# A change to a kernel

A Trainium2 kernel in raw Bass. Each change is traced through the code before it is run; then its result is given, and at the end why.

## The kernel

This version passes the check below. Parts that the changes do not touch are left out, as marked.

~~~python
import concourse.bass as bass
from concourse import mybir
from contextlib import ExitStack
from functools import lru_cache
F32 = mybir.dt.float32
F32R = mybir.dt.float32r
BF16 = mybir.dt.bfloat16
I32 = mybir.dt.int32
ALU = mybir.AluOpType
ACT = mybir.ActivationFunctionType
AX = mybir.AxisListType
P = 128
RING = 3
BATCHES = 16
TURN = 32
GROUPS = 8
JOBS = [
    ("k", 0, -64, 0), ("normT1", 0, -64, 2), ("q", 0, -52, 1), ("v", 0, -51, 2),
    ("shift", 0, 4, 2),
    ("attQ", 0, 56, 3), ("attQ", 1, 56, 0), ("attT", 0, 60, 3), ("wo", 0, 68, 0),
    ("normT2", 0, 80, 0),
    ("gateup", 0, 85, 2), ("gateup", 1, 89, 1), ("gateup", 2, 93, 2), ("gateup", 3, 97, 1), ("gateup", 4, 101, 1), ("gateup", 5, 104, 0),
    ("down", 0, 112, 3), ("down", 1, 116, 1),
# ... lines 24 to 39 stand in the diff
def when(kind, ahead, every, parts):
    steps = {}
    for n in range(BATCHES):
        for k in range(parts):
            steps.setdefault(TURN * n + ahead + k * every + SHIFT.get((kind, n), 0), []).append((n, k))
    return steps
def due(kind, step, parts=1):
    return when(kind, LAG[kind], EVERY.get(kind, 0), parts).get(step, [])
def jobs_at(step):
    return [(kind, idx, n, bank) for kind, idx, ahead, bank in JOBS for n, _ in when(kind, ahead, 0, 1).get(step, []) if kind != "k" or n % 2 == 0]
def count(n, per, k):
# ... lines 51 to 56 stand in the diff
def steps(step):
    for i in range(FIRST, LAST + 1):
        step(i)
def build(nc, x, ctx, wqT, bq, wkT, bk, wvT, bv, woT, bo, temp, tempc, wgT, wuT, wdT, out):
    NB, NQ, C = x.shape
    NKV = ctx.shape[2]
    H = temp.shape[0]
    D = C // H
    HID = wgT.shape[1]
    CC = C // P
    QT = NQ // P
    HC = H // CC
    FC = HID // P
    VW = 2 * D
    HQ = 4
    SCALE = float(D) ** -0.5
    EPS = 1e-5
    DEQ = 1.0 / 127.0
    HG = 2
    HALF = 8
    PROBS = 6
    AG = H * QT // GROUPS
    Q_PARTS = (0, 1, 0, 2, 0, 1)
    K_PARTS = (0, 0, 1, 0, 2, 1)
    KS_ROWS = len(Q_PARTS) * D
    assert CC == 2 and QT == 2 and H * 16 == C and FC == 6 and NB == 16
    assert H == HG * GROUPS and AG * NKV <= 512 and NB == BATCHES
    es = ExitStack()
    with es:
        def sb(name, shape, dt=F32):
            return es.enter_context(nc.sbuf_tensor(name, shape, dt))
        def psum(name, shape):
            return es.enter_context(nc.psum_tensor(name, shape, F32))
        def sem(name):
            return es.enter_context(nc.semaphore(name))
        wq = sb("wq", [P, 2, CC, C], F32R)
        wk = sb("wk", [P, 2, CC, C], F32R)
        wv = sb("wv", [P, 2, CC, C], F32R)
        wo = sb("wo", [P, 2, CC, C], F32R)
        wg = sb("wg", [P, 2, CC, HID], F32R)
        wu = sb("wu", [P, 2, CC, HID], F32R)
        wd = sb("wd", [P, 2, FC, C], F32R)
        temp_row = sb("temp_row", [P, H])
        temp_col = sb("temp_col", [P, CC])
        bq_col = sb("bq_col", [P, CC])
        bk_col = sb("bk_col", [P, CC])
        bv_row = sb("bv_row", [P, C])
        bo_row = sb("bo_row", [P, C])
        ident = sb("ident", [P, P])
        wide_any = sb("wide_any", [P, 1])
        ones_col = sb("ones_col", [P, 1])
        wide_int = sb("wide_int", [1, 1], I32)
        minus_half = sb("minus_half", [P, QT])
        eps_col = sb("eps_col", [P, QT])
        zero_col = sb("zero_col", [P, QT])
        x_tok = sb("x_tok", [P, RING, QT, C])
        x_res = sb("x_res", [P, RING, QT, C])
        ctx_raw = sb("ctx_raw", [P, 2, CC, 2, NKV])
        ctxT = sb("ctxT", [P, 2, CC, 2, NKV], F32R)
        stats = sb("stats", [P, 2, QT, 6])
        meanvar = sb("meanvar", [P, 2, QT, 2])
        vareps = sb("vareps", [P, 2, QT])
        minus_mean = sb("minus_mean", [P, 2, QT])
        norm_bias = sb("norm_bias", [P, 2, QT])
        rstd = sb("rstd", [P, 2, QT])
        xn1 = sb("xn1", [P, QT, C])
        xn2 = sb("xn2", [P, QT, C])
        xn1T = sb("xn1T", [P, 2, CC, NQ], F32R)
        xn2T = sb("xn2T", [P, 2, CC, NQ], F32R)
        q3 = sb("q3", [P, 3, CC, NQ], BF16)
        k3 = sb("k3", [P, 3, CC, 2, NKV], BF16)
# ... lines 128 to 134 stand in the diff
        probs = sb("probs", [P, PROBS, HG * NQ])
        pv_T = sb("pv_T", [P, H // HQ, NQ])
        rsum = sb("rsum", [P, QT, H])
        att = sb("att", [P, QT, C])
        attT = sb("attT", [P, 2, CC, NQ], F32R)
        x1 = sb("x1", [P, RING, QT, C])
        tanh_g = sb("tanh_g", [P, 2, NQ])
        hid = sb("hid", [P, 2, NQ])
        hidT = sb("hidT", [P, 2, FC, NQ], F32R)
# ... lines 144 to 152 stand in the diff
        ps_b = psum("ps_b", [P, 512])
        ps_o = psum("ps_o", [P, HALF // HQ, NQ])
        ps_w = [psum(f"ps_w{b}", [P, 512]) for b in range(4)]
        weight_in = {k: sem(f"w{k}_in") for k in "kqvo"}
        bk_in, temp_in, bv_in, bo_in = sem("bk_in"), sem("temp_in"), sem("bv_in"), sem("bo_in")
        gate_in, up_in, down_in = sem("gate_in"), sem("up_in"), sem("down_in")
        x_in = [sem(f"x_in{r}") for r in range(RING)]
# ... lines 160 to 174 stand in the diff
        hi = {k: sem(f"{k}_hi") for k in ("shift", "normT2", "normT1", "q", "attT", "k", "ctx", "hid")}
        mid = {k: sem(f"{k}_mid") for k in ("q", "k")}
        xn1_done, xn2_done = sem("xn1_done"), sem("xn2_done")
        pv_copied = sem("pv_copied")
        exp_done, tanh_done = sem("exp_done"), sem("tanh_done")
        emptied = {k: sem(f"{k}_emptied") for k in ("shift", "normT2", "down", "gateup", "normT1", "q", "attQ", "attT", "k", "v", "wo")}
        a_max, rsum_done = sem("a_max"), sem("rsum_done")
        stats1, stats2 = sem("stats1"), sem("stats2")
        var1, var2 = sem("var1"), sem("var2")
        gated_done = sem("gated_done")
        hid_lo_last = sem("hid_lo_last")
        eps1, eps2 = sem("eps1"), sem("eps2")
        rstd1, rstd2 = sem("rstd1"), sem("rstd2")
        norm1, norm2 = sem("norm1"), sem("norm2")
        ctx_lo, hid_lo, xres_done = sem("ctx_lo"), sem("hid_lo"), sem("xres_done")
        lowest = {k: sem(f"{k}_lowest") for k in ("q", "k")}
        per_batch = {"gateup": FC, "down": QT, "attQ": QT}
        PV = H // HQ
        def job_count(kind, idx, n):
            return n // 2 + 1 if kind == "k" else count(n, per_batch.get(kind, 1), idx + 1)
        before, holder = {}, {}
# ... lines 196 to 201 left out
        def wait_hidden_lo(eng, n, f):
            if f < 0:
                n, f = n - 1, f + FC
            if f == FC - 1:
                at_least(eng, hid_lo_last, count(n, 1, 1))
            else:
                at_least(eng, hid_lo, count(n, FC - 1, f + 1))
        def per_chunk(t):
            return t.rearrange("p c b k -> p c (b k)")
        block = es.enter_context(nc.Block())
        @block.sync
        def _(sp):
            def row(v):
# ... lines 215 to 220 stand in the diff
                for b in range(2):
                    sp.dma_start(ctx_raw[:, pr % 2, :, b], ctx[n + b].rearrange("(c p) k -> p c k", p=P)).then_inc(ctx_in[pr % 2], 16)
            def load_x(n):
                at_least(sp, xn1_done, count(n - RING, 1, 1))
                sp.dma_start(x_tok[:, n % RING], x[n].rearrange("(t p) c -> p t c", p=P)).then_inc(x_in[n % RING], 16)
            load_x(0)
            load_weight("k", wkT)
            load_ctx(0)
            sp.dma_start(bk_col[:], bk).then_inc(bk_in, 16)
            sp.dma_start(temp_row[:], temp.rearrange("h a b -> (a b) h").to_broadcast([P, H])).then_inc(temp_in, 16)
# ... lines 231 to 248 stand in the diff
                    sp.dma_start(bo_row[:], row(bo).to_broadcast([P, C])).then_inc(bo_in, 16)
                for n, _ in due("load ctx", i):
                    if n > 0 and n % 2 == 0:
                        load_ctx(n)
                for n, _ in due("load x", i):
                    if n > 0:
                        load_x(n)
                for n, _ in due("shift rows", i):
                    sp.wait_ge(emptied["shift"], count(n, 1, 1))
# ... lines 258 to 279 stand in the diff
            pool.wait_ge(ident_done, 1)
            nc.gpsimd.affine_select(out=ident[:], in_=ident[:], compare_op=ALU.not_equal, fill=1.0, base=0,
                                    pattern=[[-1, P]], channel_multiplier=1).then_inc(ident_done, 1)
            nc.gpsimd.memset(minus_half[:], -0.5)
            nc.gpsimd.memset(eps_col[:], EPS)
# ... lines 285 to 310 stand in the diff
                nc.gpsimd.tensor_tensor(vareps[:, which], meanvar[:, which, :, 1], eps_col[:], ALU.add).then_inc(eps_sem, 1)
                pool.wait_ge(eps_sem, count(n, 1, 1))
                nc.gpsimd.tensor_tensor(rstd[:, which], vareps[:, which], minus_half[:], ALU.pow).then_inc(out_sem, 1)
                pool.wait_ge(out_sem, count(n, 1, 1))
                nc.gpsimd.tensor_tensor(norm_bias[:, which], minus_mean[:, which], rstd[:, which], ALU.mult).then_inc(norm_sem, 1)
            def hidden_lo(n, f):
                pool.wait_ge(hi["hid"], count(n, FC, f + 1))
                nc.gpsimd.tensor_tensor(hidT[:, 1, f], hid[:, f % 2], hidT[:, 0, f].bitcast(F32), ALU.subtract).then_inc(hid_lo, 1)
            def third(kind, n, t, rest):
                pool.wait_ge(mid[kind], job_count(kind, 0, n))
# ... lines 321 to 329 stand in the diff
                for n, _ in due("rsqrt2", i):
                    rsqrt(1, n, var2, eps2, rstd2, norm2)
                for n, _ in due("q third", i):
                    third("q", n, q3, q_rest)
                for n, _ in due("ctx lo", i):
                    if n % 2 == 0:
                        pool.wait_ge(hi["ctx"], n // 2 + 1)
                        nc.gpsimd.tensor_tensor(per_chunk(ctxT[:, 1]), per_chunk(ctx_raw[:, n // 2 % 2]), per_chunk(ctxT[:, 0]).bitcast(F32), ALU.subtract).then_inc(ctx_lo, 1)
                for n, _ in due("bias x_res", i):
                    pool.wait_ge(xres_in[n % RING], slot_count(n, 1, 1) * 16)
                    if n == 0:
                        pool.wait_ge(bo_in, 16)
                    for t in range(QT):
                        last = nc.gpsimd.tensor_tensor(x_res[:, n % RING, t], x_res[:, n % RING, t], bo_row[:], ALU.add)
                    last.then_inc(xres_done, 1)
                for n, _ in due("rsqrt1", i):
                    rsqrt(0, n, var1, eps1, rstd1, norm1)
            steps(step)
        @block.scalar
# ... lines 349 to 363 stand in the diff
                for c in range(CC):
                    last = nc.scalar.activation(t[:, 0, c], bank_of(kind, 0)[:, c * w:(c + 1) * w], ACT.Identity, bias=bias[:, c:c + 1])
                last.then_inc(hi[kind], 1)
            def middle(kind, n, t, rest):
                act.wait_ge(emptied[kind], job_count(kind, 0, n))
                nc.scalar.activation(t[:, 1], rest[:], ACT.Copy).then_inc(mid[kind], 1)
            def norm_apply(which, src, dst, n, norm_sem, done):
                act.wait_ge(norm_sem, count(n, 1, 1))
                for t in range(QT):
                    last = nc.scalar.activation(dst[:, t], src[:, t], ACT.Identity, bias=norm_bias[:, which, t:t + 1], scale=rstd[:, which, t:t + 1])
                last.then_inc(done, 1)
            def hidden_hi(n, f):
                if f == 0:
                    at_least(act, full["down"], count(n - 1, QT, QT))
                act.wait_ge(emptied["gateup"], count(n, FC, f + 1))
                nc.scalar.activation(hidT[:, 0, f], hid[:, f % 2], ACT.Copy).then_inc(hi["hid"], 1)
            def step(i):
                for n, gb in due("exp", i, GROUPS):
                    e = count(n, GROUPS, gb)
                    at_least(act, pv_done, (e - PROBS) // (GROUPS // 2) + 1)
                    act.wait_ge(b_full, count(n, GROUPS, gb + 1))
# ... lines 385 to 391 stand in the diff
                    nc.scalar.activation(pv_T[:, 2 * half:2 * half + 2], ps_o[:], ACT.Copy).then_inc(pv_copied, 1)
                for n, f in due("tanh", i, FC):
                    act.wait_ge(full["gateup"], count(n, FC, f + 1))
                    at_least(act, gated_done, count(n, FC, f - 1))
                    nc.scalar.activation(tanh_g[:, f % 2], bank_of("gateup", f)[:, 0:NQ], ACT.Tanh, scale=DEQ / 2).then_inc(tanh_done, 1)
                for n, _ in due("shift hi", i):
                    if n > 0:
                        act.wait_ge(shift_in[(n - 1) % RING], slot_count(n - 1, 1, 1) * 32)
                    act.wait_ge(full["shift"], count(n, 1, 1))
                    nc.scalar.activation(shiftT[:, 0], bank_of("shift", 0)[0:H, 0:NQ], ACT.Copy).then_inc(hi["shift"], 1)
# ... lines 402 to 408 stand in the diff
                for n, _ in due("normT1 hi", i):
                    at_least(act, full["q"], count(n - 1, 1, 1))
                    high("normT1", n, xn1T[:, 0].rearrange("p c q -> p (c q)"), bank_of("normT1", 0)[:])
                for n, _ in due("k mid", i):
                    if n % 2 == 0:
                        middle("k", n, k3, k_rest)
                for n, _ in due("q mid", i):
                    middle("q", n, q3, q_rest)
                for n, _ in due("normT2 hi", i):
                    at_least(act, full["gateup"], count(n - 1, FC, FC))
                    high("normT2", n, xn2T[:, 0].rearrange("p c q -> p (c q)"), bank_of("normT2", 0)[:])
                for n, _ in due("ctx hi", i):
                    if n % 2 == 0:
                        act.wait_ge(ctx_in[n // 2 % 2], (n // 4 + 1) * 2 * 16)
                        at_least(act, full["v"], count(n - 1, 1, 1))
                        nc.scalar.activation(per_chunk(ctxT[:, 0]), per_chunk(ctx_raw[:, n // 2 % 2]), ACT.Copy).then_inc(hi["ctx"], 1)
                for n, _ in due("norm1", i):
                    at_least(act, full["normT1"], count(n - 1, 1, 1))
                    norm_apply(0, x_tok[:, n % RING], xn1, n, norm1, xn1_done)
# ... lines 428 to 439 stand in the diff
        @block.vector
        def _(dve):
            def split_weight(k, w):
                raw = raw_w[:, "kqvo".index(k)]
                nc.vector.tensor_copy(w[:, 0], raw).then_inc(w_ready[k], 1)
                dve.wait_ge(w_ready[k], 1)
                nc.vector.tensor_tensor(w[:, 1], raw, w[:, 0].bitcast(F32), ALU.subtract).then_inc(w_ready[k], 1)
            def scale_query_weight():
# ... lines 448 to 454 left out
                nc.vector.tensor_mul(bq_col[:], bq_col[:], temp_col[:])
                dve.wait_ge(weight_in["q"], 16)
                for c in range(CC):
                    for m in range(CC):
                        part = raw_w[:, "kqvo".index("q"), c, m * P:(m + 1) * P].rearrange("p (d h) -> p d h", d=D)
                        last = nc.vector.tensor_tensor(part, part, temp_row[:, m * HC:(m + 1) * HC].unsqueeze(1).to_broadcast([P, D, HC]), ALU.mult)
# ... lines 461 to 467 left out
            def low(kind, n, dst, src, hi_part):
                dve.wait_ge(hi[kind], count(n, 1, 1))
                nc.vector.tensor_tensor(dst, src, hi_part, ALU.subtract).then_inc(emptied[kind], 1)
            def rest_of(kind, n, t, rest, w, bias):
                at_least(dve, lowest[kind], job_count(kind, 0, n) - 1)
                dve.wait_ge(hi[kind], job_count(kind, 0, n))
                for c in range(CC):
                    last = nc.vector.scalar_tensor_tensor(rest[:, c], bank_of(kind, 0)[:, c * w:(c + 1) * w], bias[:, c:c + 1],
                                                          t[:, 0, c], ALU.add, ALU.subtract)
                last.then_inc(emptied[kind], 1)
            def norm_stats(which, src, n, stats_sem):
                for t in range(QT):
                    last = nc.vector.bn_stats(stats[:, which, t], src[:, t])
                last.then_inc(stats_sem, 1)
            def norm_var(which, n, var_sem):
                for t in range(QT):
                    last = nc.vector.bn_aggr(meanvar[:, which, t], stats[:, which, t])
                last.then_inc(var_sem, 1)
            def flat(t):
                return t.rearrange("p c q -> p (c q)")
            def down(n, t):
                dve.wait_ge(full["down"], count(n, QT, t + 1))
                if t == 0:
                    at_least(dve, stored[n % RING], slot_count(n - RING, 1, 2) * 16)
                nc.vector.scalar_tensor_tensor(y[:, n % RING, t], bank_of("down", t)[:, 0:C], 0.5 * DEQ * DEQ * DEQ, x1[:, n % RING, t],
                                               ALU.mult, ALU.add).then_inc(emptied["down"], 1)
            def integer_weight_lo(k, w):
                dve.wait_ge(gint_hi, k + 1)
                flat = w[:, 1].rearrange("p c n -> p (c n)")
# ... lines 497 to 504 stand in the diff
            def step(i):
                if i == START["weight q"]:
                    scale_query_weight()
                    split_weight("q", wq)
                if i == START["weight o"]:
                    dve.wait_ge(weight_in["o"], 16)
                    split_weight("o", wo)
# ... lines 512 to 526 stand in the diff
                for n, ga in due("max", i, GROUPS):
                    if ga == 0:
                        at_least(dve, full["shift"], count(n - RING, 1, 1))
                    dve.wait_ge(a_full, count(n, GROUPS, ga + 1))
                    qt, h0 = ga * AG // H, ga * AG % H
                    nc.vector.tensor_reduce(negmax[:, n % RING, qt, h0:h0 + AG], ps_a[ga % 2][:, 0:AG * NKV].rearrange("p (h k) -> p h k", h=AG),
                                            AX.X, ALU.max, negate=True).then_inc(a_max, 1)
                for n, _ in due("k rest", i):
                    if n % 2 == 0:
                        rest_of("k", n, k3.rearrange("p a c b k -> p a c (b k)"), k_rest.rearrange("p c b k -> p c (b k)"), 2 * NKV, bk_col)
                for n, _ in due("x1", i):
                    dve.wait_ge(full["wo"], count(n, 1, 1))
                    dve.wait_ge(xres_done, count(n, 1, 1))
                    if n == 0:
                        dve.wait_ge(gint_lo, 3)
# ... lines 542 to 554 stand in the diff
                    nc.vector.tensor_tensor(hidT[:, 1, f], hid[:, f % 2], hidT[:, 0, f].bitcast(F32), ALU.subtract).then_inc(hid_lo_last, 1)
                for n, _ in due("q rest", i):
                    rest_of("q", n, q3, q_rest, NQ, bq_col)
                for n, _ in due("var1", i):
                    dve.wait_ge(stats1, count(n, 1, 1))
                    norm_var(0, n, var1)
                for n, t in due("y", i, QT):
                    down(n, t)
                for n, _ in due("normT2 lo", i):
                    low("normT2", n, flat(xn2T[:, 1]), bank_of("normT2", 0)[:], flat(xn2T[:, 0]).bitcast(F32))
                for n, _ in due("v", i):
# ... lines 566 to 568 left out
                    at_least(dve, pv_done, count(n - RING, 2, 2))
                    dve.wait_ge(full["v"], count(n, 1, 1))
                    nc.vector.tensor_tensor(v_one[n % RING][:, :, 0:D], bank_of("v", 0)[0:NKV, 0:C].rearrange("p (h d) -> p h d", d=D),
                                            bv_row[0:NKV].rearrange("p (h d) -> p h d", d=D), ALU.add).then_inc(emptied["v"], 1)
                for n, t in due("rsum", i, QT):
                    o = bank_of("attQ", t)[:].rearrange("p (h v) -> p h v", v=VW)
                    dve.wait_ge(full["attQ"], count(n, QT, t + 1))
                    nc.vector.reciprocal(rsum[:, t], o[:, :, D]).then_inc(rsum_done, 1)
                for n, _ in due("att", i):
                    at_least(dve, full["attT"], count(n - 1, 1, 1))
                    for t in range(QT):
                        o = bank_of("attQ", t)[:].rearrange("p (h v) -> p h v", v=VW)
                        dve.wait_ge(rsum_done, count(n, QT, t + 1))
                        nc.vector.tensor_tensor(att[:, t].rearrange("p (h d) -> p h d", d=D), o[:, :, 0:D],
                                                rsum[:, t].unsqueeze(2).to_broadcast([P, H, D]), ALU.mult).then_inc(emptied["attQ"], 1)
                for n, f in due("gate", i, FC):
                    ps = bank_of("gateup", f)
                    wait_hidden_lo(dve, n, f - 2)
                    dve.wait_ge(tanh_done, count(n, FC, f + 1))
                    nc.vector.scalar_tensor_tensor(hid[:, f % 2], tanh_g[:, f % 2], 1.0, ps[:, 0:NQ], ALU.add, ALU.mult).then_inc(gated_done, 1)
                for n, f in due("hid", i, FC):
                    ps = bank_of("gateup", f)
                    dve.wait_ge(gated_done, count(n, FC, f + 1))
                    nc.vector.tensor_tensor(hid[:, f % 2], hid[:, f % 2], ps[:, NQ:2 * NQ], ALU.mult).then_inc(emptied["gateup"], 1)
                for n, _ in due("shift lo", i):
                    low("shift", n, shiftT[:, 1], bank_of("shift", 0)[0:H, 0:NQ], shiftT[:, 0])
                for n, _ in due("normT1 lo", i):
                    low("normT1", n, flat(xn1T[:, 1]), bank_of("normT1", 0)[:], flat(xn1T[:, 0]).bitcast(F32))
                for n, _ in due("attT lo", i):
# ... lines 598 to 600 left out
        def _(pe):
            PARTS = [(0, 0), (1, 0), (0, 1)]
            pe.wait_ge(ident_done, 2)
# ... lines 604 to 607 left out
            def pair(sums):
                for k in range(len(sums[0])):
                    for one in sums:
                        dst, lhsT, rhs = one[k]
                        last = nc.tensor.matmul(dst, lhsT, rhs, start=(k == 0 and one is sums[0]), stop=(k == len(one) - 1), skip_group_check=True)
                return last
            def add(terms, start=False, stop=False):
# ... lines 615 to 625 left out
            def job(kind, idx, n, ps):
# ... lines 627 to 636 left out
                elif kind == "attT":
                    pe.wait_ge(emptied["attQ"], count(n, QT, QT))
                    last = transposes(ps, att)
                elif kind == "attQ":
                    if idx == 0:
                        pe.wait_ge(pv_copied, count(n, 2, 2))
                    for k in range(PV):
                        last = nc.tensor.transpose(ps[:, k * P:(k + 1) * P], pv_T[:, k, idx * P:(idx + 1) * P], ident[:])
                elif kind == "q":
                    if n == 0:
                        pe.wait_ge(w_ready["q"], 2)
                    pe.wait_ge(emptied["normT1"], count(n, 1, 1))
                    last = pair([[(ps[:, m * NQ:(m + 1) * NQ], wq[:, a, c, m * P:(m + 1) * P], xn1T[:, b, c]) for a, b in PARTS for c in range(CC)] for m in range(CC)])
                elif kind == "k":
# ... lines 651 to 653 left out
                    for m in range(CC):
                        last = product(ps[:, m * 2 * NKV:(m + 1) * 2 * NKV],
                                       [(wk[:, a, c, m * P:(m + 1) * P], ctxT[:, b, c].rearrange("p b k -> p (b k)")) for a, b in PARTS for c in range(CC)])
                elif kind == "v":
                    if n == 0:
                        pe.wait_ge(w_ready["v"], 2)
                    last = product(ps[0:NKV, 0:C], [(ctxT[:, a, c, n % 2], wv[:, b, c]) for a, b in PARTS for c in range(CC)])
                elif kind == "wo":
                    if n == 0:
                        pe.wait_ge(w_ready["o"], 2)
                    pe.wait_ge(emptied["attT"], count(n, 1, 1))
                    last = pair([[(ps[:, t * C:(t + 1) * C], attT[:, a, c, t * P:(t + 1) * P], wo[:, b, c]) for a, b in PARTS for c in range(CC)] for t in range(QT)])
                elif kind == "gateup":
                    if idx == 0:
                        pe.wait_ge(emptied["normT2"], count(n, 1, 1))
                    def terms(parts, c):
                        return [(ps[:, k * NQ:(k + 1) * NQ], w[:, a, c, idx * P:(idx + 1) * P], xn2T[:, b, c]) for a, b in parts for k, w in enumerate((wg, wu))]
                    add(terms([(0, 0)], 0), start=True)
                    add_if_wide(terms([(1, 0)], 0) + terms([(1, 0)], 1))
                    last = add(terms([(0, 0)], 1) + terms([(0, 1)], 0) + terms([(0, 1)], 1), stop=True)
                elif kind == "down":
                    def terms(parts, f):
                        return [(ps[:, 0:C], hidT[:, a, f, idx * P:(idx + 1) * P], wd[:, b, f]) for a, b in parts]
                    for f in range(FC):
                        if idx == 0:
                            wait_hidden_lo(pe, n, f)
                        if f == FC - 1:
                            add_if_wide([term for c in range(FC) for term in terms([(0, 1)], c)])
# ... lines 682 to 712 stand in the diff
                    if before[kind, idx, n]:
                        pe.wait_ge(emptied[before[kind, idx, n][0]], job_count(*before[kind, idx, n]))
                    job(kind, idx, n, ps_w[bank])
                for n, half in due("pv", i, 2):
                    pe.wait_ge(exp_done, count(n, GROUPS, (half + 1) * GROUPS // 2))
                    if half == 0:
                        pe.wait_ge(emptied["v"], count(n, 1, 1))
                    if half == 0 and n == 0:
                        pe.wait_ge(wide_set, 1)
                    at_least(pe, pv_copied, count(n, 2, half))
                    for k in range(HALF):
                        h = half * HALF + k
                        last = nc.tensor.matmul(ps_o[k % HQ * VW:(k % HQ + 1) * VW, k // HQ], v_one[n % RING][:, h],
                                                probs[0:NKV, count(n, GROUPS, h // HG) % PROBS, h % HG * NQ:(h % HG + 1) * NQ], start=True, stop=True)
                    last.then_inc(pv_done, 1)
            steps(step)
_ORDER = ["x", "ctx", "wqT", "bq", "wkT", "bk", "wvT", "bv", "woT", "bo", "temp", "tempc", "wgT", "wuT", "wdT"]
def kernel(**inputs):
# ... lines 731 to 738 left out
    def chunks(v):
# ... lines 740 to 742 left out
    data = {
        "x": a["x"], "ctx": a["ctx_1024"].transpose(0, 2, 1),
        "wqT": by_depth(a["Wq"].T), "bq": chunks(a["bq"]), "wkT": by_depth(a["Wk"].T), "bk": chunks(a["bk"]), "wvT": head_order(a["Wv"]).T, "bv": head_order(a["bv"]),
        "woT": head_order(a["Wo"].T), "bo": a["bo"], "temp": a["temperature"],
        "tempc": chunks(np.repeat(a["temperature"], d)),
        "wgT": a["w_gate"].T, "wuT": a["w_up"].T, "wdT": a["w_down"].T,
    }
    data = {k: np.ascontiguousarray(v) for k, v in data.items()}
# ... lines 751 to 756 left out
~~~

## The check

Each version is built for the chip and then run in the instruction-level simulator with its race detector on. The run must end, and the outputs must be finite and agree with the reference within bounds. A version can fail by a data race, a semaphore race, a deadlock, NaN or inf, wrong values, a read of memory that it has not written, or a refusal by the build. The simulator fills memory that was never written with NaN and refuses most reads of bytes that still belong to an earlier tile. The race detector takes semaphore waits and drains, with what follows from them, as order. Queue order serves between TensorE's matmuls and transposes, except in the row-tile case below; on another engine it does not order a compute instruction's write after an earlier compute instruction's read, whatever the distance. It also counts as data races, when nothing orders them, two engines on one PSUM bank and 32-partition quadrant, reads included; two matmuls from different row tiles of one tiling mode into one bank and quadrant; and two Pool instructions in which different Q7 cores both read or both write the same 16 partitions, the cores being counted from each operand's start partition. A wait on an engine's compute instruction covers its earlier compute instructions. Most reads of SBUF or PSUM bytes last written under another tensor's name are refused, padding included.

## Change 1, to the kernel above

~~~diff
--- before.py
+++ after.py
@@ -24,16 +24,16 @@
 ]
 LAG = {
     "load ctx": -96, "load x": -95, "k rows": -62, "q rows": -50, "shift rows": 7, "load x_res": -4, "store": 118,
-    "ctx lo": -78, "rsqrt1": -76, "k third": -60, "q third": -48, "bias x_res": -2, "rsqrt2": 74, "hid lo": 87,
+    "ctx lo": -78, "rsqrt1": -76, "k third": -60, "q third": -48, "bias x_res": -2, "rsqrt2": 74, "hid lo dve": 94, "hid lo": 87,
     "ctx hi": -80, "norm1": -68, "normT1 hi": -63, "k hi": -64, "k mid": -60, "q hi": -52, "q mid": -48,
     "shift hi": 4, "exp": 16, "pv copy": 37, "attT hi": 61, "norm2": 78, "normT2 hi": 81, "tanh": 85, "hid hi": 89,
     "stats1": -84, "var1": -80, "normT1 lo": -63, "k rest": -64, "q rest": -52, "v": -48, "max": -24, "shift lo": 4,
     "rsum": 56, "att": 57, "attT lo": 60, "x1": 68, "stats2": 72, "var2": 73, "normT2 lo": 81, "gate": 86, "hid": 87, "hid lo last": 108, "y": 112,
     "A": -24, "B": 16, "pv": 32,
 }
-EVERY = {"rsum": 1, "k rows": 1, "q rows": 1, "exp": 4, "A": 4, "B": 4, "max": 4, "pv": 16, "pv copy": 16, "tanh": 4, "gate": 4, "hid": 4, "hid hi": 4, "hid lo": 4, "y": 4}
-START = {"load wv": -60, "load wo": -40, "load bv": -59, "load bo": -39, "weight q": -64, "weight o": -40, "weight v": -60, "ones rows": -62, "load wg": -66, "load wu": -64, "load wd": -62,
-         "int hi": (-34, -20, -6), "int lo": (-33, -19, -5), "look": (-30, -16, -2), "tell": 2, "sum": 6, "told": 7, "read": 61}
+EVERY = {"rsum": 1, "k rows": 1, "q rows": 1, "exp": 4, "A": 4, "B": 4, "max": 4, "pv": 16, "pv copy": 16, "tanh": 4, "gate": 4, "hid": 4, "hid hi": 4, "hid lo dve": 4, "hid lo": 4, "y": 4}
+START = {"load wv": -66, "load wo": -40, "load bv": -59, "load bo": -39, "weight q": -64, "weight o": -40, "weight v": -60, "load wg": (-50, -49), "load wu": (-48, -47), "load wd": (-46, -45),
+         "int hi": (-34, -20, -6), "int lo": (-33, -19, -5), "squares": (-30, -29, -16, -15, -2, -1), "tell": 2, "sum": 6, "told": 7, "read": 61}
 FIRST, LAST = -96, TURN * (BATCHES - 1) + 122
 SHIFT = {}
 @lru_cache(None)
@@ -51,6 +51,8 @@
     return n * per + k
 def slot_count(n, per, k):
     return (n // RING) * per + k
+def pair_count(pair):
+    return (pair // 2 + 1) * (6 * 16)
 def at_least(eng, sem, value):
     if not (isinstance(value, int) and value <= 0):
         eng.wait_ge(sem, value)
@@ -128,7 +130,7 @@
         q_rest = sb("q_rest", [P, CC, NQ])
         k_rest = sb("k_rest", [P, CC, 2, NKV])
         qs = [sb(f"qs{r}", [KS_ROWS + 2, H, NQ], BF16) for r in range(RING)]
-        ks = [sb(f"ks{r}", [KS_ROWS + 2, H, NKV], BF16) for r in range(RING)]
+        ks = [sb(f"ks{r}", [KS_ROWS + 2, H, 2, NKV], BF16) for r in range(2)]
         v_one = [sb(f"v_one{r}", [NKV, H, VW]) for r in range(RING)]
         negmax = sb("negmax", [P, RING, QT, H])
         shiftT = sb("shiftT", [H, 2, NQ], BF16)
@@ -144,9 +146,6 @@
         y = sb("y", [P, RING, QT, C])
         raw_w = probs[:].rearrange("p a (b c) -> p a b c", c=C)
         wide_sq = hid[:].rearrange("p a q -> p (a q)")
-        WIDE_LEFT = 64
-        wide_one = tanh_g[:].rearrange("p a q -> p (a q)")
-        WIDE_STEPS = 3 * 6 - 1 + 3
         raw_int = [y[:].bitcast(I32).rearrange("p r t c -> p (r t c)"), x1[:].bitcast(I32).rearrange("p r t c -> p (r t c)"),
                    x_res[:].bitcast(I32).rearrange("p r t c -> p (r t c)")]
         ps_a = [psum(f"ps_a{b}", [P, 512]) for b in range(2)]
@@ -160,15 +159,16 @@
         xres_in = [sem(f"xres_in{r}") for r in range(RING)]
         ctx_in = [sem(f"ctx_in{r}") for r in range(2)]
         qs_in = [sem(f"qs_in{r}") for r in range(RING)]
-        ks_in = [sem(f"ks_in{r}") for r in range(RING)]
+        ks_in = [sem(f"ks_in{r}") for r in range(2)]
         shift_in = [sem(f"shift_in{r}") for r in range(RING)]
+        last_stored = sem("last_stored")
         stored = [sem(f"stored{r}") for r in range(RING)]
         consts_done = sem("consts_done")
         ident_done = sem("ident_done")
         temp_step = sem("temp_step")
         k_ones_set, v_ones_set = sem("k_ones_set"), sem("v_ones_set")
         w_ready = {k: sem(f"w{k}_ready") for k in "kqvo"}
-        wide_got, wide_all, wide_col, wide_sum, wide_set = sem("wide_got"), sem("wide_all"), sem("wide_col"), sem("wide_sum"), sem("wide_set")
+        wide_squares, wide_diag, wide_all, wide_col, wide_sum, wide_set = sem("wide_squares"), sem("wide_diag"), sem("wide_all"), sem("wide_col"), sem("wide_sum"), sem("wide_set")
         gint_hi, gint_lo = sem("gint_hi"), sem("gint_lo")
         full = {k: sem(f"{k}_full") for k in ("shift", "normT2", "down", "gateup", "normT1", "q", "attQ", "attT", "k", "v", "wo")}
         a_full, b_full, pv_done = sem("a_full"), sem("b_full"), sem("pv_done")
@@ -215,6 +215,10 @@
                 return v.rearrange("(a n) -> a n", a=1)
             def load_weight(k, w):
                 sp.dma_start(raw_w[:, "kqvo".index(k)], w.rearrange("(c p) n -> p c n", p=P)).then_inc(weight_in[k], 16)
+            def load_integers(k, half):
+                w, chunks, arrived = ((wgT, CC, gate_in), (wuT, CC, up_in), (wdT, FC, down_in))[k]
+                part = slice(half * chunks // 2, (half + 1) * chunks // 2)
+                sp.dma_start(raw_int[k].rearrange("p (c n) -> p c n", c=chunks)[:, part], w.rearrange("(c p) n -> p c n", p=P)[:, part]).then_inc(arrived, 16)
             def load_ctx(n):
                 pr = n // 2
                 at_least(sp, ctx_lo, pr - 1)
@@ -231,18 +235,24 @@
             sp.dma_start(temp_col[:], tempc).then_inc(temp_in, 16)
             sp.dma_start(bq_col[:], bq).then_inc(temp_in, 16)
             load_weight("q", wqT)
-            def stack(kind, n, part, t, dst, arrived, parts):
+            def stack(kind, n, part):
                 at_least(sp, b_full, count(n - RING, GROUPS, GROUPS))
                 sp.wait_ge((hi, mid, lowest)[part][kind], job_count(kind, 0, n))
-                src = t[:, part, :, n % 2] if kind == "k" else t[:, part]
+                if kind == "k":
+                    dst, src, arrived, parts = ks[n // 2 % 2], k3[:, part], ks_in[n // 2 % 2], K_PARTS
+                else:
+                    dst, src, arrived, parts = qs[n % RING], q3[:, part], qs_in[n % RING], Q_PARTS
                 for r in range(len(parts)):
                     if parts[r] == part:
-                        sp.dma_start(dst[n % RING][r * D:(r + 1) * D], src).then_inc(arrived[n % RING], 16)
+                        sp.dma_start(dst[r * D:(r + 1) * D], src).then_inc(arrived, 16)
             def step(i):
                 if i == START["load wv"]:
                     load_weight("v", wvT)
                 if i == START["load wo"]:
                     load_weight("o", woT)
+                for k, name in enumerate(("load wg", "load wu", "load wd")):
+                    if i in START[name]:
+                        load_integers(k, START[name].index(i))
                 if i == START["load bv"]:
                     sp.dma_start(bv_row[:], row(bv).to_broadcast([P, C])).then_inc(bv_in, 16)
                 if i == START["load bo"]:
@@ -258,22 +268,29 @@
                     for part in range(2):
                         sp.dma_start(qs[n % RING][KS_ROWS + part:KS_ROWS + part + 1], shiftT[:, part]).then_inc(shift_in[n % RING], 16)
                 for n, part in due("k rows", i, 3):
-                    stack("k", n, part, k3, ks, ks_in, K_PARTS)
+                    if n % 2 == 0:
+                        stack("k", n, part)
                 for n, _ in due("load x_res", i):
                     at_least(sp, emptied["wo"], count(n - RING, 1, 1))
                     if n == 0:
                         sp.wait_ge(gint_lo, 3)
                     sp.dma_start(x_res[:, n % RING], x[n].rearrange("(t p) c -> p t c", p=P)).then_inc(xres_in[n % RING], 16)
                 for n, part in due("q rows", i, 3):
-                    stack("q", n, part, q3, qs, qs_in, Q_PARTS)
+                    stack("q", n, part)
                 for n, _ in due("store", i):
-                    sp.wait_ge(emptied["down"], count(n, QT, QT))
-                    sp.dma_start(out[n].rearrange("(t p) c -> p t c", p=P), y[:, n % RING]).then_inc(stored[n % RING], 16)
+                    if n == NB - 1:
+                        for t in range(QT):
+                            sp.wait_ge(emptied["down"], count(n, QT, t + 1))
+                            sp.dma_start(out[n, t * P:(t + 1) * P], y[:, n % RING, t]).then_inc(last_stored, 16)
+                    else:
+                        sp.wait_ge(emptied["down"], count(n, QT, QT))
+                        sp.dma_start(out[n].rearrange("(t p) c -> p t c", p=P), y[:, n % RING]).then_inc(stored[n % RING], 16)
             for r in range(RING):
                 sp.sem_inc(stored[r], 16)
             steps(step)
             for r in range(RING):
-                sp.wait_ge(stored[r], 16 * (1 + len(range(r, NB, RING))))
+                sp.wait_ge(stored[r], 16 * (1 + len(range(r, NB - 1, RING))))
+            sp.wait_ge(last_stored, 16 * QT)
         @block.gpsimd
         def _(pool):
             nc.gpsimd.memset(ident[:], 0.0).then_inc(ident_done, 1)
@@ -285,26 +302,9 @@
             nc.gpsimd.memset(zero_col[:], 0.0)
             nc.gpsimd.memset(ones_col[:], 1.0).then_inc(consts_done, 1)
             pool.wait_ge(consts_done, 1)
-            def look_for_wide(k):
-                pool.wait_ge(gint_lo, k + 1)
-                flat = (wg, wu, wd)[k][:, 1].bitcast(F32).rearrange("p c n -> p (c n)")
-                done = 6 * k - (k > 0)
-                for part in range(3):
-                    piece = flat[:, part * 512:(part + 1) * 512]
-                    if k + part == 0:
-                        nc.gpsimd.tensor_tensor(wide_sq, piece, piece, ALU.mult).then_inc(wide_got, 1)
-                        done += 1
-                        continue
-                    pool.wait_ge(wide_got, done)
-                    nc.gpsimd.tensor_tensor(wide_one, piece, piece, ALU.mult).then_inc(wide_got, 1)
-                    pool.wait_ge(wide_got, done + 1)
-                    nc.gpsimd.tensor_tensor(wide_sq, wide_sq, wide_one, ALU.add).then_inc(wide_got, 1)
-                    done += 2
-                if k == 2:
-                    for half in (256, 128, 64):
-                        pool.wait_ge(wide_got, done)
-                        nc.gpsimd.tensor_tensor(wide_sq[:, 0:half], wide_sq[:, 0:half], wide_sq[:, half:2 * half], ALU.add).then_inc(wide_got, 1)
-                        done += 1
+            for pair in range(2):
+                nc.gpsimd.memset(ks[pair][KS_ROWS:], 1.0).then_inc(k_ones_set, 1)
+                pool.wait_ge(k_ones_set, pair + 1)
             def rsqrt(which, n, got, eps_sem, out_sem, norm_sem):
                 pool.wait_ge(got, count(n, 1, 1))
                 nc.gpsimd.tensor_tensor(minus_mean[:, which], zero_col[:], meanvar[:, which, :, 0], ALU.subtract)
@@ -321,9 +321,8 @@
                 nc.gpsimd.tensor_tensor(t[:, 2], rest[:], t[:, 1], ALU.subtract).then_inc(lowest[kind], 1)
             def step(i):
                 for n, f in due("hid lo", i, FC - 1):
-                    hidden_lo(n, f)
-                if i in START["look"]:
-                    look_for_wide(START["look"].index(i))
+                    if n < NB - 1:
+                        hidden_lo(n, f)
                 for n, _ in due("k third", i):
                     if n % 2 == 0:
                         third("k", n, k3, k_rest)
@@ -349,15 +348,16 @@
         def _(act):
             def integer_weight(k):
                 arrived, w = ((gate_in, wg), (up_in, wu), (down_in, wd))[k]
-                act.wait_ge(arrived, 16)
+                act.wait_ge(arrived, 2 * 16)
                 nc.scalar.activation(w[:, 0].rearrange("p c n -> p (c n)"), raw_int[k], ACT.Copy).then_inc(gint_hi, 1)
             def high(kind, n, dst, src):
                 act.wait_ge(full[kind], count(n, 1, 1))
                 nc.scalar.activation(dst, src, ACT.Copy).then_inc(hi[kind], 1)
-            def highest(kind, n, t, w, bias, arrived):
-                for back in ((2, 1) if kind == "k" else (1,)):
-                    if n >= back:
-                        act.wait_ge(arrived[(n - back) % RING], slot_count(n - back, 1, 1) * (6 * 16))
+            def highest(kind, n, t, w, bias):
+                if kind == "k" and n > 0:
+                    act.wait_ge(ks_in[(n // 2 - 1) % 2], pair_count(n // 2 - 1))
+                if kind == "q" and n > 0:
+                    act.wait_ge(qs_in[(n - 1) % RING], slot_count(n - 1, 1, 1) * (6 * 16))
                 if kind == "k" and n == 0:
                     act.wait_ge(bk_in, 16)
                 act.wait_ge(full[kind], job_count(kind, 0, n))
@@ -385,7 +385,7 @@
                     nc.scalar.activation(probs[0:NKV, e % PROBS], ps_b[0:NKV], ACT.Exp).then_inc(exp_done, 1)
                 for n, _ in due("k hi", i):
                     if n % 2 == 0:
-                        highest("k", n, k3.rearrange("p a c b k -> p a c (b k)"), 2 * NKV, bk_col, ks_in)
+                        highest("k", n, k3.rearrange("p a c b k -> p a c (b k)"), 2 * NKV, bk_col)
                 for n, half in due("pv copy", i, 2):
                     at_least(act, full["attQ"], count(n - 1, QT, QT))
                     act.wait_ge(pv_done, count(n, 2, half + 1))
@@ -402,7 +402,7 @@
                 for n, f in due("hid hi", i, FC):
                     hidden_hi(n, f)
                 for n, _ in due("q hi", i):
-                    highest("q", n, q3, NQ, bq_col, qs_in)
+                    highest("q", n, q3, NQ, bq_col)
                 for n, _ in due("norm2", i):
                     at_least(act, full["normT2"], count(n - 1, 1, 1))
                     norm_apply(1, x1[:, n % RING], xn2, n, norm2, xn2_done)
@@ -428,12 +428,6 @@
                 for n, _ in due("attT hi", i):
                     at_least(act, full["wo"], count(n - 1, 1, 1))
                     high("attT", n, attT[:, 0].rearrange("p c q -> p (c q)"), bank_of("attT", 0)[:])
-                if i == START["load wg"]:
-                    act.dma_start(raw_int[0].rearrange("p (c n) -> p c n", c=CC), wgT.rearrange("(c p) n -> p c n", p=P)).then_inc(gate_in, 16)
-                if i == START["load wu"]:
-                    act.dma_start(raw_int[1].rearrange("p (c n) -> p c n", c=CC), wuT.rearrange("(c p) n -> p c n", p=P)).then_inc(up_in, 16)
-                if i == START["load wd"]:
-                    act.dma_start(raw_int[2].rearrange("p (c n) -> p c n", c=FC), wdT.rearrange("(c p) n -> p c n", p=P)).then_inc(down_in, 16)
                 if i in START["int hi"]:
                     integer_weight(START["int hi"].index(i))
             steps(step)
@@ -497,8 +491,11 @@
                 nc.vector.tensor_tensor(flat, raw_int[k], w[:, 0].bitcast(F32).rearrange("p c n -> p (c n)"),
                                         ALU.subtract).then_inc(gint_lo, 1)
             def tell_if_wide():
-                dve.wait_ge(wide_got, WIDE_STEPS)
-                nc.vector.reduce_max(wide_any[:], wide_sq[:, 0:WIDE_LEFT], AX.X).then_inc(wide_all, 1)
+                dve.wait_ge(wide_squares, 6)
+                dve.wait_ge(ident_done, 2)
+                nc.vector.tensor_tensor(wide_sq[:, 0:P], ps_o[:, 0, 0:P], ident[:], ALU.mult).then_inc(wide_diag, 1)
+                dve.wait_ge(wide_diag, 1)
+                nc.vector.reduce_max(wide_any[:], wide_sq[:, 0:P], AX.X).then_inc(wide_all, 1)
                 dve.wait_ge(wide_all, 1)
                 dve.wait_ge(consts_done, 1)
                 nc.vector.tensor_scalar(wide_any[:], wide_any[:], 0.0, None, ALU.is_gt).then_inc(wide_col, 1)
@@ -512,15 +509,11 @@
                 if i == START["weight v"]:
                     dve.wait_ge(weight_in["v"], 16)
                     split_weight("v", wv)
-                if i == START["ones rows"]:
-                    for r in range(RING):
-                        last = nc.vector.memset(ks[r][KS_ROWS:], 1.0)
-                    last.then_inc(k_ones_set, 1)
                 if i == START["tell"]:
                     tell_if_wide()
                 if i == START["told"]:
                     dve.wait_ge(wide_sum, 1)
-                    nc.vector.tensor_copy(wide_int[:], ps_o[0:1, 0, 0:1]).then_inc(wide_set, 1)
+                    nc.vector.tensor_copy(wide_int[:], ps_o[0:1, 1, 0:1]).then_inc(wide_set, 1)
                 if i in START["int lo"]:
                     k = START["int lo"].index(i)
                     integer_weight_lo(k, (wg, wu, wd)[k])
@@ -542,13 +535,19 @@
                     nc.vector.tensor_tensor(flat(x1[:, n % RING]), bank_of("wo", 0)[:], flat(x_res[:, n % RING]), ALU.add).then_inc(emptied["wo"], 1)
                 for n, _ in due("stats2", i):
                     dve.wait_ge(emptied["wo"], count(n, 1, 1))
+                    at_least(dve, var2, count(n - 1, 1, 1))
                     norm_stats(1, x1[:, n % RING], n, stats2)
                 for n, _ in due("var2", i):
                     dve.wait_ge(stats2, count(n, 1, 1))
                     norm_var(1, n, var2)
                 for n, _ in due("stats1", i):
                     dve.wait_ge(x_in[n % RING], slot_count(n, 1, 1) * 16)
+                    at_least(dve, var1, count(n - 1, 1, 1))
                     norm_stats(0, x_tok[:, n % RING], n, stats1)
+                for n, f in due("hid lo dve", i, FC - 1):
+                    if n == NB - 1:
+                        dve.wait_ge(hi["hid"], count(n, FC, f + 1))
+                        nc.vector.tensor_tensor(hidT[:, 1, f], hid[:, f % 2], hidT[:, 0, f].bitcast(F32), ALU.subtract).then_inc(hid_lo, 1)
                 for n, _ in due("hid lo last", i):
                     f = FC - 1
                     dve.wait_ge(hi["hid"], count(n, FC, FC))
@@ -682,31 +681,40 @@
                         last = add(terms([(0, 0), (1, 0)], f), start=(f == 0), stop=(f == FC - 1))
                 last.then_inc(full[kind], 1)
             wide = []
+            def squares_of_low_parts(piece):
+                w = (wg, wu, wd)[piece // 2][:, 1].rearrange("p c n -> p (c n)")
+                pe.wait_ge(gint_lo, piece // 2 + 1)
+                for k in range(6):
+                    part = w[:, (piece % 2 * 6 + k) * P:(piece % 2 * 6 + k + 1) * P]
+                    last = nc.tensor.matmul(ps_o[:, 0, 0:P], part, part, start=(piece == 0 and k == 0), stop=(piece == 5 and k == 5), skip_group_check=True)
+                last.then_inc(wide_squares, 1)
             def step(i):
+                if i in START["squares"]:
+                    squares_of_low_parts(START["squares"].index(i))
                 if i == START["sum"]:
                     pe.wait_ge(wide_col, 1)
-                    nc.tensor.matmul(ps_o[0:1, 0, 0:1], wide_any[:], ones_col[:], start=True, stop=True).then_inc(wide_sum, 1)
+                    nc.tensor.matmul(ps_o[0:1, 1, 0:1], wide_any[:], ones_col[:], start=True, stop=True).then_inc(wide_sum, 1)
                 if i == START["read"]:
                     pe.wait_ge(wide_set, 1)
                     wide.append(pe.value_load(wide_int[0:1, 0:1]))
                 for n, ga in due("A", i, GROUPS):
                     if ga == 0:
                         pe.wait_ge(qs_in[n % RING], slot_count(n, 1, 1) * (6 * 16))
-                        pe.wait_ge(ks_in[n % RING], slot_count(n, 1, 1) * (6 * 16))
+                        pe.wait_ge(ks_in[n // 2 % 2], pair_count(n // 2))
                     at_least(pe, a_max, count(n, GROUPS, ga) - 1)
                     qt, h0 = ga * AG // H, ga * AG % H
                     for k in range(AG):
                         last = nc.tensor.matmul(ps_a[ga % 2][:, k * NKV:(k + 1) * NKV], qs[n % RING][0:KS_ROWS, h0 + k, qt * P:(qt + 1) * P],
-                                                ks[n % RING][0:KS_ROWS, h0 + k], start=True, stop=True)
+                                                ks[n // 2 % 2][0:KS_ROWS, h0 + k, n % 2], start=True, stop=True)
                     last.then_inc(a_full, 1)
                 for n, gb in due("B", i, GROUPS):
                     if gb == 0 and n == 0:
-                        pe.wait_ge(k_ones_set, 1)
+                        pe.wait_ge(k_ones_set, 2)
                     if gb == 0:
                         pe.wait_ge(shift_in[n % RING], slot_count(n, 1, 1) * 32)
                     at_least(pe, exp_done, count(n, GROUPS, gb))
                     for k in range(HG):
-                        last = nc.tensor.matmul(ps_b[0:NKV, k * NQ:(k + 1) * NQ], ks[n % RING][:, gb * HG + k], qs[n % RING][:, gb * HG + k],
+                        last = nc.tensor.matmul(ps_b[0:NKV, k * NQ:(k + 1) * NQ], ks[n // 2 % 2][:, gb * HG + k, n % 2], qs[n % RING][:, gb * HG + k],
                                                 start=True, stop=True)
                     last.then_inc(b_full, 1)
                 for kind, idx, n, bank in jobs_at(i):
~~~

### Trace

1. Hunks in order.
- Tables: new "hid lo dve" (94, every 4); "load wv" -60 to -66; wg/wu/wd loads in halves at -50 to -45; "look" becomes "squares"; "ones rows" goes.
- `pair_count` added.
- `ks`: two slots of [KS_ROWS + 2, H, 2, NKV] instead of three; `wide_one` removed.
- Semaphores: `ks_in` has two; new `last_stored`, `wide_squares`, `wide_diag`.
- SP: `load_integers`; `stack` copies k once per even batch; the last store is split.
- Pool: `look_for_wide` removed; memsets of `ks[pair][KS_ROWS:]`; `hidden_lo` skips batch 15.
- ACT: wait for 32; `highest` waits; integer loads removed.
- DVE: `tell_if_wide` reads `ps_o[:, 0, 0:P]`; `wide_int` reads `ps_o[0:1, 1, 0:1]`; ones memsets removed; `var1`/`var2` waits; "hid lo dve".
- PE: `squares_of_low_parts`; sum moved; new `ks` indices; `k_ones_set` 2.

2. Shapes. C = 256, H = 16, D = 16, NQ = 256, VW = 32, KS_ROWS = 96, HID = 768, AG = 4, NKV at most 128. `ks` grows from 3 to 4 units of 16·NKV·2 bytes, at most 4 KiB per partition. NKV is not printed, so the total cannot be formed. `ps_o` is [128, 2, 256] fp32, 2048 bytes, so `ps_o[:, 0]` and `ps_o[:, 1]` share one bank.

3. k stack layout. Old source `k3[:, part, :, n % 2]` is [128, CC, NKV] into [16, H, NKV]: partition p = 8d + j and chunk c give row d, head 2j + c. New source [128, CC, 2, NKV] into [16, H, 2, NKV] keeps that map and adds the batch inside, which `ks[..][0:KS_ROWS, h0 + k, n % 2]` selects. Both sides hold 512·NKV elements.

4. `ks_in` counts. K_PARTS gives 3 + 2 + 1 = 6 DMAs, 96 per pair. Pairs 0, 2, 4, 6 use slot 0: `pair_count` gives 96, 192, 288, 384. Pairs 1 and 7 give 96 and 384 on slot 1. Can increments of pair p+2 meet a wait for pair p? They follow `hi["k"]` of pair p+2, and ACT waited there for pair p+1 and earlier for pair p. PE's wait in A of batches 2p and 2p+1 precedes their B, which SP waits for through `b_full`. The waits see whole totals only.

5. Does the overwrite of a `ks` slot overtake its readers? `stack("k", n)` writes slot n // 2 % 2, last read by batches n-4 and n-3. The wait is `b_full >= count(n - 3, 8, 8)`: for n = 4 it is 16, all B groups of batch 1; for n = 14 it is 96, batch 11. A of batch n-3 is earlier on TensorE and covered. B of n-3 ends at step 32n - 52 and needs "shift rows" at 32n - 89, earlier in SP's stream than 32n - 62, so no cycle forms. These readers are ordered.

6. `k3` reuse. ACT overwrites `k3[:, 0]` at batch n after `pair_count(n // 2 - 1)`: n = 2 waits `ks_in[0]` 96, all six reads of pair 0. `middle` follows on ACT, and `third` follows `mid`. All three parts are protected.

7. Ones rows. The Pool memset starts at partition 96 and covers 96 and 97 in SBUF, which Pool may write. `pool.wait_ge(k_ones_set, pair + 1)` separates the two memsets, and `consts_done` separates the first from the earlier constants. The last wait precedes the first step instruction. Stack DMAs write rows 0 to 95 only. B at n = 0 waits for 2.

8. Integer loads. `raw_int` aliases `y`, `x1`, `x_res`, 1536 int32 each; halves are chunks 0:1 and 1:2, or 0:3 and 3:6, disjoint. ACT waits 32, the full total. Nothing writes those tensors earlier: `x_res` and `x1` wait `gint_lo` 3. SP reaches step -50 after stack waits on `lowest["k"]` (step -60) and `hi["q"]` (-52), none of which depend on "int hi" at -34. "load wv" at -66 only issues earlier into `raw_w[:, 2]`, with its `weight_in["v"]` wait unchanged.

9. Squares on PE. Each low part has 1536 columns, 12 blocks of 128: piece 0 takes blocks 0 to 5, piece 1 blocks 6 to 11, piece 5 ends at column 1536. `gint_lo >= piece // 2 + 1` covers the DVE write. Operands are F32R in SBUF, as in the projection matmuls. The Trainium skill, PSUM page, says a first matmul clears the written bits of its whole bank. Between steps -30 and -1 no other matmul targets `ps_o`; "pv" begins at 32. The 36 matmuls accumulate, and `wide_squares` reaches 6.

10. The flag. The diagonal times `ident` is a sum of squares, positive exactly when a low part is nonzero. DVE has one PSUM input. Bank order: squares, `wide_squares` 6, DVE read, `wide_diag`, `wide_all`, `wide_col`, PE sum, `wide_sum`, DVE copy, `wide_set`, first pv matmul. The sum's `start=True` clears bits only after the diagonal was read. `wide_sq` is a view of `hid`, written before its read; the first gate write comes later on DVE, after the `wide_all` wait.

11. Removed Pool waits: `gint_lo` and `wide_got`. Did Pool's later work lean on `gint_lo`? "bias x_res" waits `xres_in`, which follows SP's `gint_lo` wait. The gate matmuls follow PE's own `gint_lo >= 3` at step -2. `tanh_g` loses a writer and a reader only.

12. `hid_lo` now has two incrementers. Pool gives 75 for batches 0 to 14; DVE gives 76 to 80. Can a DVE increment meet a wait meant for Pool's? DVE's first waits `hi["hid"] >= 91`; ACT's `hidden_hi(15, 0)` waited `full["down"] >= 30`, and down(14, 0) waited `hid_lo >= 75`. All Pool increments precede it. The same wait orders the write to `hidT[:, 1, f]` after batch 14's reads.

13. DVE order for batch 15, relative steps. Low of f at 94 + 4f; gate of f + 2 at 86 + 4(f + 2) = 94 + 4f, later in the same `step`, so `wait_hidden_lo(dve, n, f)` waits on an instruction already issued. "hid hi" f is at 89 + 4f and needs "hid" at 87 + 4f. The low of f = 4 falls at step 590, below LAST = 602. No cycle, and `hid[:, f % 2]` is overwritten only after the read.

14. New `var` waits. stats1(n) at 32n - 84 waits var1(n-1) from 32n - 112; stats2 at 72 waits var2 from 41. Both are already issued.

15. Stores. Batch 15 uses slot 0: `range(0, 15, 3)` has 5 stores, 16·6 = 96; slots 1 and 2 also 96. The halves wait `emptied["down"]` 31 and 32, write disjoint rows of `out[15]`, and end at `last_stored` 32. down(15) waits `stored[0] >= (4 + 2)·16 = 96`, which is reached.

16. No fault was found. The riskiest new access is the DMA into the two-slot `ks`, closed by `at_least(sp, b_full, count(n - RING, GROUPS, GROUPS))`. SBUF space is the one total left unformed. The forecast is a pass.

Verdict before the run: it passes the check (chance of passing: 82 in 100).

### Result

The version passed the check.

## Why change 1 passed

A near version failed with a data race:

~~~text
RaceCondition: Serialization hazard (Pool instruction with Q7 core 0 writing SBUF partitions 96-111 then Pool instruction with Q7 core 6 writing SBUF partitions 96-111): the earlier instruction is Pool instruction #13 and engine Pool is only synchronized with Pool instructions through #11 when the current instruction issues; two Q7 cores both reading, or both writing, the same 16 SBUF partitions at the same time can corrupt data and hang the Pool engine (seen on trn2 hardware). Make the Pool engine wait for the earlier instruction's completion before it issues the current one.
Earlier instruction:
[cut]
~~~

From that version to this one:

~~~diff
--- before.py
+++ after.py
@@ -304,6 +304,6 @@
             pool.wait_ge(consts_done, 1)
             for pair in range(2):
-                last = nc.gpsimd.memset(ks[pair][KS_ROWS:], 1.0)
-            last.then_inc(k_ones_set, 1)
+                nc.gpsimd.memset(ks[pair][KS_ROWS:], 1.0).then_inc(k_ones_set, 1)
+                pool.wait_ge(k_ones_set, pair + 1)
             def rsqrt(which, n, got, eps_sem, out_sem, norm_sem):
                 pool.wait_ge(got, count(n, 1, 1))
@@ -710,5 +710,5 @@
                 for n, gb in due("B", i, GROUPS):
                     if gb == 0 and n == 0:
-                        pe.wait_ge(k_ones_set, 1)
+                        pe.wait_ge(k_ones_set, 2)
                     if gb == 0:
                         pe.wait_ge(shift_in[n % RING], slot_count(n, 1, 1) * 32)
~~~

The easiest place to break was the move of the ones rows from DVE to Pool. `ks[pair][KS_ROWS:]` starts at partition 96 (6 × 16). The deciding rule comes from the check and the message: Q7 cores are counted from the operand's start partition, so this memset has core 0 writing partitions 96-111, while an operand that starts at partition 0 has core 6 there. Two cores writing the same 16 partitions must be kept apart by a wait or an explicit drain, whichever tensors they write.

In the near version both memsets were issued and nothing on Pool waited for them. The message shows core 0 first and core 6 second. The earlier instruction is one of the `ks` memsets, the only Pool operands that start at partition 96. The later one is likely the next Pool write over all 128 partitions, the "ctx lo" write to `ctxT[:, 1]` at step -78.

In the passing version `pool.wait_ge(k_ones_set, pair + 1)` follows each memset, so both are complete before the step loop begins. `pool.wait_ge(consts_done, 1)` closes the other side, against the full-width constant memsets. The semaphore now ends at 2, and PE's `k_ones_set` wait is 2 to match. In the earlier kernel DVE wrote these rows, so the hazard did not arise. The message reports that it can corrupt data and hang Pool on trn2; this version on a chip is not run.

The trace in hindsight. Step 7 decided it. "The last wait precedes the first step instruction" is the closing line, though the step never stated the Q7 core rule and presented the wait mainly as separating the two memsets. Both of those start at partition 96, while the message's pair is core 0 against core 6. Step 8 is false in one detail: the `hi["q"]` wait does not come before step -50 but falls inside it, after the first `load_integers` call; its conclusion stands. Step 3's partition map and steps 2 and 16 rested on left-out lines and the unprinted NKV; the pass settles the layout and the SBUF space for the build and the simulator. Step 16 ranked the `ks` DMA riskiest, whereas the near version failed at the Pool memsets.

To carry over. When a write that starts at a partition other than 0 moves onto Pool, check that a wait or an explicit drain on Pool separates it from the Pool writes before and after it that cover the same 16 partitions from a different start partition, even in other tensors.
